# A change to a kernel

A Trainium2 kernel in raw Bass. Each change is traced through the code before it is run; then its result is given, and at the end why.

## The inputs

The reference program's inputs, by name, type and shape:

~~~text
L0_attn_x: float32 [8, 512, 128]
L0_attn_Wq: float32 [128, 128]
L0_attn_bq: float32 [128]
L0_attn_Wdown: float32 [128, 32]
L0_attn_bdown: float32 [32]
L0_attn_Wup: float32 [32, 256]
L0_attn_bup: float32 [256]
L0_attn_Wout: float32 [128, 128]
L0_attn_bout: float32 [128]
L0_ffn_ln1_weight: float32 [128]
L0_ffn_ln1_bias: float32 [128]
L0_ffn_ln2_weight: float32 [128]
L0_ffn_ln2_bias: float32 [128]
L0_ffn_qkv_weight: float32 [192, 128]
L0_ffn_proj_weight: float32 [128, 128]
L0_ffn_router_weight: float32 [128, 8]
L0_ffn_moe_w1: float32 [8, 128, 256]
L0_ffn_moe_w2: float32 [8, 256, 128]
~~~

## The kernel

This version passes the check below. Parts that the changes do not touch are left out, as marked.

~~~python
from contextlib import ExitStack
import numpy as np
import concourse.bass as bass
from concourse import mybir
F32 = mybir.dt.float32
BF16 = mybir.dt.bfloat16
U32 = mybir.dt.uint32
ALU = mybir.AluOpType
ACT = mybir.ActivationFunctionType
AX_X = mybir.AxisListType.X
P = 128
S, T, D = 8, 512, 128
TT = T // P
NT = S * TT
H, HD = 16, 8
LAT = 32
G, QH = 4, 4
GW = (QH + 2) * HD
QKV = G * GW
E, FF, TOPK = 8, 256, 2
FH = FF // P
CAP = int(np.ceil(S * T * TOPK / E * 1.25))
CT = CAP // P
SLOTS = E * CAP
HALVES = NT * E // P
EPS = 1e-5
# ... lines 27 to 44 stand in the diff
    slots_d = nc.dram_tensor("slot_rows", (SLOTS + S * T * TOPK, ROW), F32, kind="Internal").ap()
    expert_d = nc.dram_tensor("expert_rows", (SLOTS + TOPK * CAP, D), F32, kind="Internal").ap()
    with ExitStack() as ctx:
        def sb(name, shape, dt=F32):
            return ctx.enter_context(nc.sbuf_tensor(name, shape, dt))
        def ps(name, shape, dt=F32):
            return ctx.enter_context(nc.psum_tensor(name, shape, dt))
        def sem(name):
            return ctx.enter_context(nc.semaphore(name))
        def room(of, at, *shape):
            n = int(np.prod(shape))
            names = [f"a{k}" for k in range(len(shape))]
            return of[:, at:at + n].rearrange(f"p ({' '.join(names)}) -> p {' '.join(names)}", **dict(zip(names, shape)))
        first = dict(identf=identf, ln1w=ln1w, wqkv=wqkv, ln1b=ln1b, wrouter=wrouter, ln2w=ln2w)
        later = dict(wdown=wdown, bdown=bdown, wq=wq, bq=bq, wupk=wupk, wupv=wupv, wproj=wproj, ln2b=ln2b,
                     wout=wout, bout=bout.rearrange("(o d) -> o d", o=1), ones1=ones1, rev8=rev8, ebase=ebase, dump=dump, tri=tri, allones=allones, earlier=earlier)
        sizes = dict(identf=[P, P], ln1w=[P, 1], ln1b=[P, 1], wqkv=[P, QKV], wdown=[P, LAT], bdown=[LAT, 1], wq=[P, D], bq=[1, D],
# ... lines 62 to 68 stand in the diff
        m33 = sb("m33", [LAT + 1, P])
        eps = sb("eps", [P, 2])
        xn_all = sb("xn_all", [P, TT, S, D])
        rows_all = sb("rows_all", [P, TT * S * ROW])
        block_q = room(rows_all, 0, TT, G, S, QH * HD)
        block_kv = sb("block_kv", [P, TT, S, ZQ - D])
        z2x = room(rows_all, 0, TT, S, ROW)
        xr = room(rows_all, 0, S, TT, D)
        qkv_h = sb("qkv_h", [P, 3, S, TT * D])
        q_all, k_all, v_all = (qkv_h[:, i] for i in range(3))
        prod = sb("prod", [P, 6 * H * H * HD])
        prodA, prodB, prodC = (room(prod, i * 2 * H * H * HD, 2, H * H * HD) for i in range(3))
        zeros = room(prodC[:, 1, :], 0, 1, ROW)
        score = sb("score", [P, 2, TT * H * H])
        hmax = sb("hmax", [P, 2, TT * H])
        hsum = sb("hsum", [P, 2, TT * H])
        stat = sb("stat", [P, NT, 6])
        rows_of = "mean spread dev dev_z inv inv_z off off_z dif sq ratio mean2 dev2 inv2 off2".split()
# ... lines 87 to 94 stand in the diff
        less0, only0 = room(flat, 7168, P), room(flat, 7296, P)
        wqkv_s, router_s = room(flat, 7424, QKV), room(flat, 7616, E)
        spread2, spread2b, wprojT = room(flat, 7680, P), room(flat, 7808, P), room(flat, 7936, P)
        rlog = room(flat, 8064, NT, E)
        rtmp = room(flat, 8320, NT, E)
        xe = room(flat, 0, 2, CT, ROW)
        xeT = room(flat, 2 * CT * ROW, CAP)
        hT = room(flat, 2 * CT * ROW + CAP, FH, CAP)
        ye = room(flat, 2 * CT * ROW + 3 * CAP, 2, CT, D)
        w1_sb = room(flat, 2 * CT * ROW + 5 * CAP, 2, FF)
        w2_sb = room(flat, 2 * CT * ROW + 5 * CAP + 2 * FF, 2, FH, D)
        yg = room(flat, 0, S, TT, TOPK, D)
        aoT = sb("aoT", [P, T])
        prodB_C = room(prod, 2 * H * H * HD, 4, H * H * HD)
        value_buf = [prodB_C[:, a, :] for a in range(TT)]
        UNIT = S * (S + 1) // 2 * QH * HD
        def from_key(kind, par, t):
            at = (t * S - t * (t - 1) // 2) * QH * HD
            return room(prod, (2 * kind + par) * 2 * UNIT, 2, UNIT)[:, :, at:at + (S - t) * QH * HD]
# ... lines 114 to 117 left out
        logit = sb("logit", [P, NT, E])
        best = sb("best", [P, TOPK, NT])
        onehot = room(flat, 2048, TOPK, NT, E)
        place = room(flat, 2560, NT, E)
        kept = room(flat, 2816, NT, E)
        placed = room(flat, 3072, TOPK, NT, E)
        tmp1 = sb("tmp1", [P, NT])
        slot = sb("slot", [P, TOPK, NT])
        other = sb("other", [P, TOPK, NT])
        gate = sb("gate", [P, TOPK, NT])
        ebase1 = sb("ebase1", [P, E])
        gate_e, to_e, none_e = sb("gate_e", [P, 2, CT]), sb("to_e", [P, 2, CT]), sb("none_e", [P, 2, CT])
        to_at = sb("to_at", [P, 2, CT], U32)
        tot16 = sb("tot16", [P, NT * E], BF16)
        mask16 = sb("mask16", [P, NT, E], BF16)
        scatter_at = sb("scatter_at", [P, TOPK, NT], U32)
        banks = ps("banks", [P, 8 * T])
        bank = [banks[:, i * T:(i + 1) * T] for i in range(8)]
        smax = bank[VALUE_BANK][:, S * G * HD:S * G * HD + 2 * S * QH].rearrange("p (l m) -> p l m", l=2)
        names = """first_in consts_in filled folds_made scaled_made wz_ready wz_kept lat_ready lat_kept wx_ready wx_kept
            router_made turned_w_kept router_ready router_kept wpx_kept
            moments spread_done dev_done off_done zb_done zb_part xn_done turned turn_kept piece_ready piece_kept ratio_done
# ... lines 140 to 146 stand in the diff
        x_in = [sem(f"x_in{i}") for i in range(TT)]
        w_in, ye_out, y_out = ([sem(f"{n}{i}") for i in range(2)] for n in ("w_in", "ye_out", "y_out"))
        moe_in = [sem(f"moe_in{i}") for i in range(S)]
        xe_in = [sem(f"xe_in{i}") for i in range(2 * 3)]
        block = ctx.enter_context(nc.Block())
        def wait_past(eng, name, count):
            if count > 0:
                eng.wait_ge(W[name] if isinstance(name, str) else name, count)
        n_first, n_consts = 16 * len(first), 16 * len(later)
# ... lines 156 to 158 left out
        def mrow(name, h, end=None):
            return mom[:, rows_of.index(name), h * S:(end or h + 1) * S]
        def turn_of(kind, h, g):
            k = TURNS.index((kind, h, g))
            return k + 1, bank[k % 2]
        def piece_of(kind, i, j):
# ... lines 165 to 173 stand in the diff
            return block_kv[:, h, t, 2 * par * 2 * HD:2 * (par + 1) * 2 * HD].rearrange("p (l w) -> p l w", l=2)[:, :, 0:HD]
        def block_value(h, par, t):
# ... lines 176 to 191 stand in the diff
                                         v.rearrange("p (g d) -> p g d", g=H).unsqueeze(1).broadcast_to([P, H, H, HD]), ALU.mult)
            return eng.tensor_tensor(value_buf[a].rearrange("p (h d g) -> p h d g", g=H, h=H),
                                     p.unsqueeze(2).broadcast_to([P, H, HD, H]),
                                     v.rearrange("p (d g) -> p d g", g=H).unsqueeze(1).broadcast_to([P, H, HD, H]), ALU.mult)
        @block.sync
        def _(sp):
            def load_x(h):
                sp.dma_start(xn_all[:, h], x.rearrange("s (a p) d -> p a s d", p=P)[:, h]).then_inc(x_in[h], 16)
            load_x(0)
            for n, src in first.items():
                sp.dma_start(C[n][:], src).then_inc(W["first_in"], 16)
            for h in range(1, TT):
                load_x(h)
            for n, src in later.items():
                sp.dma_start(C[n][:], src).then_inc(W["consts_in"], 16)
            sp.wait_ge(W["zero_done"], 1)
            for k in range(CT):
                sp.dma_start(slots_d[k * E * P:(k + 1) * E * P, :].rearrange("(p a) d -> p a d", p=P),
                             zeros.broadcast_to([P, E, ROW])).then_inc(W["zero_out"], 16)
            for s in range(S):
                sp.dma_start(expert_d[1 + s * E * P:1 + (s + 1) * E * P, :].rearrange("(p a) d -> p a d", p=P),
                             zeros[:, :, 0:D].broadcast_to([P, E, D])).then_inc(W["zero_rows"], 16)
            def load_weights(e):
                sp.dma_start(w1_sb[:, e % 2], w1[e]).then_inc(w_in[e % 2], 16)
                sp.dma_start(w2_sb[:, e % 2], w2[e].rearrange("(f p) d -> p f d", p=P)).then_inc(w_in[e % 2], 16)
            def load_rows(e):
                for q, (at, n) in enumerate(chunks):
                    sp.dma_start(xe[:, e % 2, at // P:(at + n) // P], slots_d[e * CAP + at:e * CAP + at + n, :]
                                 .rearrange("(a p) d -> p a d", p=P)).then_inc(xe_in[3 * (e % 2) + q], 16)
            load_weights(0)
# ... lines 222 to 228 stand in the diff
            for e in range(E - 2):
                sp.wait_ge(W["part_kept"], PARTS * e + 3)
                sp.wait_ge(W["told"], e + 1)
                load_rows(e + 2)
                sp.wait_ge(W["part_ready"], PARTS * (e + 1))
                load_weights(e + 2)
            for par in range(2):
                sp.wait_ge(ye_out[par], 16 * CT * (E // 2))
            for s in range(S):
                sp.dma_start(yg[:, s].rearrange("p a k d -> p a (k d)"),
                             expert_d[1 + s * T * TOPK:1 + (s + 1) * T * TOPK, :].rearrange("(a p k) d -> p a (k d)", p=P, k=TOPK)).then_inc(moe_in[s], 16)
            for s in range(S):
                if s < POOL_GATES:
                    sp.wait_ge(W["pool_res"], s + 1)
                else:
                    sp.wait_ge(W["res_done"], s - POOL_GATES + 1)
                sp.dma_start(out[s].rearrange("(a p) d -> p a d", p=P), xr[:, s]).then_inc(y_out[s % 2], 16)
            for par in range(2):
                sp.wait_ge(y_out[par], 16 * (S // 2))
        @block.vector
        def _(dve):
# ... lines 250 to 252 left out
            V.memset(eps[:, 1:2], EPS * EPS)
            V.memset(zb[:, :, :, 0:1], 1.0)
            V.memset(m33[LAT:LAT + 1], 0.0).then_inc(W["filled"], 1)
            V.memset(only0, 0.0)
# ... lines 257 to 263 stand in the diff
                dve.wait_ge(W[name], count[name])
            def rows_seen(h):
                for s in range(S):
                    i = V.bn_stats(stat[:, h * S + s, :], xn_all[:, h, s, :])
                i.then_inc(W["moments"], 1)
                count["moments"] += 1
            def spreads(h, end, mean, dev, done):
                J = slice(h * S, end * S)
                dve.wait_ge(W["moments"], count["moments"])
# ... lines 273 to 275 left out
                link("moments", V.tensor_tensor(sq, stat[:, J, 2], stat[:, J, 5], ALU.add))
                V.tensor_scalar(mean, mean, 0.5, None, ALU.mult)
                link("moments", V.tensor_tensor(dif, dif, dif, ALU.mult))
                V.scalar_tensor_tensor(dev, dif, float(D // 4), sq, ALU.mult, ALU.add).then_inc(W[done], 1)
            def scales(h, end, nth):
                dve.wait_ge(W["dev_done"], nth)
                at = rows_of.index("inv")
                J = slice(h * S, end * S)
                link("moments", V.reciprocal(mom[:, at:at + 2, J], mom[:, at - 2:at, J]))
# ... lines 285 to 299 left out
            def fold():
                dve.wait_ge(W["first_in"], n_first)
                V.tensor_scalar(keep[:], C["identf"][:, 0:1], -1.0, 1.0, ALU.mult, ALU.add)
                V.tensor_copy(only0[:, 0:1], C["ln1b"][:])
                V.tensor_scalar(less0, C["identf"][:], C["identf"][:, 0:1], None, ALU.subtract).then_inc(W["folds_made"], 1)
# ... lines 305 to 318 left out
            def scores_of_unit(u):
                par = u % 2
                wait_past(dve, "s_diff", u)
                wait_past(dve, "pv_prod", u - 1)
                for t in reversed(range(S)):
# ... lines 324 to 330 left out
                V.tensor_tensor(sc2[par], sc, smax.unsqueeze(3).broadcast_to([P, 2, S * QH, S]), ALU.subtract).then_inc(W["s_diff"], 1)
            def values_of_unit(u):
                h, par = u // 2, u % 2
                dve.wait_ge(W["s_exp"], u + 1)
                wait_past(dve, "unit_kept", u - 1)
# ... lines 336 to 343 left out
                i.then_inc(W["pv_prod"], 1)
                dve.wait_ge(W["s_sum"], u + 1)
                V.reciprocal(ssum[par], ssum[par]).then_inc(W["s_rsum"], 1)
            def keep_unit(u):
# ... lines 348 to 352 left out
                for l in range(2):
                    at = (2 * par + l) * QH * HD
# ... lines 355 to 357 left out
                i.then_inc(W["unit_kept"], 1)
# ... lines 359 to 362 left out
            def residual(h):
                dve.wait_ge(W["piece_kept"], piece_of("qkv", h, 0)[0])
                J = slice(h * S, (h + 1) * S)
                V.tensor_tensor(rlog[:, J], block_kv[:, h, :, QKV - D:], mrow("ratio", h).unsqueeze(2).broadcast_to([P, S, E]), ALU.mult).then_inc(W["row_of_logits"], 1)
# ... lines 367 to 370 left out
                i.then_inc(W["h1_done"], 1)
# ... lines 372 to 375 left out
                i.then_inc(W["proj_read"], 1)
                dve.wait_ge(W["h1_done"], h + 1)
# ... lines 378 to 380 left out
            def centred(h, end):
                J = slice(h * S, end * S)
                dve.wait_ge(W["router_kept"], 1)
                dve.wait_ge(W["proj_read"], end)
                step(V.tensor_tensor(rtmp[:, J], wide(mrow("mean2", h, end)), each(router[:, 0:E], (end - h) * S), ALU.mult))
                step(V.tensor_tensor(rtmp[:, J], rlog[:, J], rtmp[:, J], ALU.subtract))
            def choices(h, end, nth):
                J, n = slice(h * S, end * S), (end - h) * S
# ... lines 389 to 395 left out
                for k in range(TOPK):
# ... lines 397 to 400 left out
                    step(V.tensor_tensor(t8, t8, each(C["rev8"][:], n), ALU.mult))
# ... lines 402 to 419 left out
            V.tensor_scalar(ebase1[:], C["ebase"][:], 1.0, None, ALU.add)
# ... lines 421 to 426 left out
            dump = C["dump"][:].rearrange("p (k n) -> p k n", k=TOPK)
# ... lines 428 to 448 left out
            step(V.tensor_tensor(flat_ne(placed), flat_ne(onehot), kept.rearrange("p n e -> p (n e)").unsqueeze(1).broadcast_to([P, TOPK, NT * E]), ALU.mult))
            step(V.tensor_reduce(slot[:], placed, AX_X, ALU.add))
            step(V.tensor_scalar(other[:], slot[:], 0.0, None, ALU.is_equal))
            step(V.scalar_tensor_tensor(placed[:, 0, 0:TOPK * NT // E].rearrange("p n e -> p (n e)").rearrange("p (k n) -> p k n", k=TOPK), dump, 1.0, other[:], ALU.add, ALU.mult))
            behind = placed[:, 0, 0:TOPK * NT // E].rearrange("p n e -> p (n e)").rearrange("p (k n) -> p k n", k=TOPK)
            V.scalar_tensor_tensor(scatter_at[:], slot[:], -1.0, behind, ALU.add, ALU.add).then_inc(W["index_done"], 1)
# ... lines 455 to 465 stand in the diff
                src = rows(score[:, s % 2])
                own(V.tensor_reduce(hmax[:, s % 2], src, AX_X, ALU.max))
                V.tensor_tensor(src, src, hmax[:, s % 2].unsqueeze(2).broadcast_to([P, TT * H, H]), ALU.subtract).then_inc(W["row_diff"], 1)
            def totals(s):
                dve.wait_ge(W["row_exp"], s + 1)
# ... lines 471 to 483 stand in the diff
                    dve.wait_ge(W["pv_summed"], 2 * PE_PV.index(s) + 2)
                    src = bank[HEAD_BANK]
                else:
                    src = k_all[:, s]
                V.tensor_tensor(k_all[:, s].rearrange("p (m d) -> p m d", d=HD), src.rearrange("p (m d) -> p m d", d=HD),
                                hsum[:, s % 2].unsqueeze(2).broadcast_to([P, TT * H, HD]), ALU.mult).then_inc(W["ao_done"], 1)
            def gated(s):
                dve.wait_ge(W["silu_done"], s + 1)
                dve.wait_ge(W["attn_done"], s + 1)
                V.tensor_tensor(v_all[:, s, :], v_all[:, s, :], q_all[:, s, :], ALU.mult).then_inc(W["gate_done"], 1)
                dve.wait_ge(W["gate_done"], s - POOL_GATES + 1)
                dve.wait_ge(W["tail_in"], 16)
                V.tensor_tensor(xr[:, s], xr[:, s], v_all[:, s, :].rearrange("p (a d) -> p a d", a=TT), ALU.add).then_inc(W["res_done"], 1)
# ... lines 497 to 500 left out
            for s in range(S):
# ... lines 502 to 505 left out
                if s - 1 in PE_PV:
# ... lines 507 to 510 left out
                if s not in PE_PV:
                    normalize(s)
            for s in range(POOL_GATES, S):
                gated(s)
        @block.tensor
        def _(pe):
            M = nc.tensor
            def turn(kind, h, g, src):
                k, dst = turn_of(kind, h, g)
                wait_past(pe, "turn_kept", k - 2)
                for a in range(TT):
                    i = M.transpose(dst[:, a * P:(a + 1) * P], src[:, g * TT + a, :], C["identf"][:])
# ... lines 523 to 527 left out
            M.matmul(bank[5][:, 0:QKV], less0, wqkv_s, start=True, stop=False)
            M.matmul(bank[5][:, 0:QKV], only0, C["wqkv"][:], start=False, stop=True)
            M.matmul(bank[5][:, QKV:ZQ], less0, router_s, start=True, stop=True).then_inc(W["wz_ready"], 1)
# ... lines 531 to 535 left out
            def project_rows(h, pieces):
                for j in pieces:
                    k, dst = piece_of("qkv", h, j)
                    pe.wait_ge(W["turn_kept"], turn_of("z", h, j // 2)[0])
                    wait_past(pe, "piece_kept", bank_free(k - 1))
                    for i in range(2):
                        m = M.matmul(dst[:, i * ZQ:(i + 1) * ZQ], zT[:, h % 2, (2 * j + i) * P:(2 * j + i + 1) * P], wz[:], start=True, stop=True)
                    m.then_inc(W["piece_ready"], 1)
# ... lines 544 to 551 left out
            M.matmul(bank[5][0:LAT, 0:D], C["wdown"][:], less0, start=True, stop=True)
            M.transpose(bank[5][:, D:2 * D], C["wproj"][:], C["identf"][:]).then_inc(W["lat_ready"], 1)
            M.matmul(bank[6][:, 0:D], less0, C["wq"][:], start=True, stop=False)
            M.matmul(bank[6][:, 0:D], C["identf"][0:1, :], C["bq"][:], start=False, stop=True)
            pe.wait_ge(W["lat_kept"], 1)
            M.matmul(bank[6][:, D:2 * D], m33[:], C["wupk"][:], start=True, stop=True)
            M.matmul(bank[6][:, 2 * D:3 * D], m33[:], C["wupv"][:], start=True, stop=True).then_inc(W["wx_ready"], 1)
            pe.wait_ge(W["router_made"], 1)
            M.matmul(bank[7][:, 0:E], spread2, C["wrouter"][:], start=True, stop=True)
            M.matmul(bank[7][:, E:2 * E], spread2b, C["wrouter"][:], start=True, stop=True)
            pe.wait_ge(W["turned_w_kept"], 1)
            M.matmul(bank[7][:, 2 * E:3 * E], wprojT, router_s, start=True, stop=True).then_inc(W["router_ready"], 1)
# ... lines 564 to 567 left out
            def value_sums(u):
                par = u % 2
                pe.wait_ge(W["piece_kept"], S)
                pe.wait_ge(W["pv_prod"], u + 1)
                wait_past(pe, "unit_kept", u)
                total = bank[SUM_BANK].rearrange("p (l m d) -> p l m d", l=2, d=HD)
                for t in range(S):
                    i = M.matmul(total[:, :, t * QH:, :], C["identf"][:], from_key(1, par, t).rearrange("p l (m d) -> p l m d", d=HD),
                                 start=(t == 0), stop=(t == S - 1))
                i.then_inc(W["pv_ready"], 1)
            def turn_block(h):
                pe.wait_ge(W["unit_kept"], 2 * h + 2)
                for g in range(2):
                    turn("b", h, g, block_out[:, h % 2])
            def project_block(h):
                if h == 0:
                    pe.wait_ge(W["wpx_kept"], 1)
                    pe.wait_ge(W["wx_kept"], 1)
                wait_past(pe, "proj_read", h)
                wait_past(pe, "h1_done", h)
                for b, lo, hi in PROJ_GROUPS:
                    pe.wait_ge(W["turn_kept"], turn_of("b", h, 0 if hi <= TT else 1)[0])
# ... lines 590 to 604 stand in the diff
            turn_normed(0)
            turn_twice_normed(3)
            turn_block(0)
            value_sums(2)
            project_block(0)
# ... lines 610 to 617 left out
            value_sums(5)
            turn_normed(3)
            turn_block(2)
            value_sums(6)
            project_block(2)
# ... lines 623 to 628 stand in the diff
            for h in range(HALVES):
                i = M.matmul(bank[1][:, h * P:(h + 1) * P], mask[:, h * P:(h + 1) * P], C["allones"][:], start=True, stop=True)
            i.then_inc(W["tot_ready"], 1)
            M.matmul(bank[0][:, 0:NT * E], C["tri"][:], mask, start=True, stop=False)
            pe.wait_ge(W["tot_kept"], 1)
            for h in range(HALVES):
                i = M.matmul(bank[0][:, 0:NT * E], tot16[:, h * P:(h + 1) * P], C["earlier"][:, h * NT * E:(h + 1) * NT * E],
                             start=False, stop=(h == HALVES - 1))
            i.then_inc(W["pos_ready"], 1)
            def expert(e):
                par = e % 2
                def free(k):
                    if PARTS * e + k >= BANKS:
                        pe.wait_ge(W["part_kept"], PARTS * e + k - BANKS + 1)
                    return bank[k % BANKS]
                for q in range(3):
                    dst = free(q)
                    pe.wait_ge(xe_in[3 * par + q], 16 * (e // 2 + 1))
                    for a in range(4 * q, min(4 * q + 4, CT)):
                        i = M.transpose(dst[:, (a % 4) * P:(a % 4 + 1) * P], xe[:, par, a, 2:2 + D], C["identf"][:])
                    i.then_inc(W["part_ready"], 1)
                pe.wait_ge(w_in[par], 32 * (e // 2 + 1))
                for f in range(FH):
                    for m, (at, n) in enumerate(chunks):
                        dst = free(3 + 3 * f + m)
                        pe.wait_ge(W["part_kept"], PARTS * e + m + 1)
                        M.matmul(dst[:, 0:n], w1_sb[:, par, f * P:(f + 1) * P], xeT[:, at:at + n],
                                 start=True, stop=True).then_inc(W["part_ready"], 1)
                for q in range(3):
                    dst = free(3 + 3 * FH + q)
                    pe.wait_ge(W["part_kept"], PARTS * e + 3 + 3 * (FH - 1) + q + 1)
                    for a in range(4 * q, min(4 * q + 4, CT)):
                        for f in range(FH):
                            i = M.matmul(dst[:, (a % 4) * P:(a % 4 + 1) * P], hT[:, f, a * P:(a + 1) * P],
                                         w2_sb[:, par, f, :], start=(f == 0), stop=(f == FH - 1))
                    i.then_inc(W["part_ready"], 1)
            def sum_values(s, p):
                n = PE_PV.index(s)
                pe.wait_ge(W["pv_made"], 2 * n + p + 1)
                wait_past(pe, "ao_done", PE_PV[n - 1] + 1 if n else 0)
                for g in range(H):
                    i = M.matmul(bank[HEAD_BANK][:, 2 * p * D:2 * (p + 1) * D].rearrange("p (a h d) -> p a h d", a=2, h=H), C["identf"][:],
                                 prodB_C[:, 2 * p:2 * p + 2].rearrange("p a (h g d) -> p g a h d", g=H, h=H)[:, g], start=(g == 0), stop=(g == H - 1))
                i.then_inc(W["pv_summed"], 1)
            def attention_out(s):
                pe.wait_ge(W["ao_done"], s + 1)
                wait_past(pe, "attn_done", s)
                for a in range(TT):
                    i = M.transpose(bank[OUT_BANK][:, a * P:(a + 1) * P], k_all[:, s, a * D:(a + 1) * D], C["identf"][:])
                i.then_inc(W["ao_ready"], 1)
                pe.wait_ge(W["aoT_done"], s + 1)
                M.matmul(bank[OUT_BANK].rearrange("p (a d) -> p a d", a=TT), C["ones1"][:], C["bout"][:].unsqueeze(1).broadcast_to([1, TT, D]), start=True, stop=False)
                for a in range(TT):
                    i = M.matmul(bank[OUT_BANK][:, a * D:(a + 1) * D], aoT[:, a * P:(a + 1) * P], C["wout"][:], start=False, stop=(a == TT - 1))
                i.then_inc(W["attn_ready"], 1)
            def tail_sum(s):
                wait_past(pe, "silu_done", s - BANKS + 1)
                dst = bank[s % BANKS].rearrange("p (a d) -> p a d", a=TT)
                M.matmul(dst, C["identf"][:], xn_all[:, :, s, :], start=True, stop=False)
                pe.wait_ge(moe_in[s], 16)
# ... lines 689 to 720 stand in the diff
            for s in range(POOL_GATES, S):
                tail_sum(s)
        @block.scalar
        def _(act):
            A = nc.scalar
# ... lines 726 to 738 left out
            def keep_turned(kind, h, g, dst):
                k, src = turn_of(kind, h, g)
                act.wait_ge(W["turned"], k)
                A.copy(dst[:, g * T:(g + 1) * T], src[:]).then_inc(W["turn_kept"], 1)
            def keep_z(h):
                if h >= 2:
                    act.wait_ge(W["piece_ready"], piece_of("qkv", h - 2, 0)[0])
                for g in range(2):
                    keep_turned("z", h, g, zT[:, h % 2])
            def keep_qkv(h, pieces):
                for j in pieces:
                    k, src = piece_of("qkv", h, j)
                    act.wait_ge(W["piece_ready"], k)
                    two = src[:, 0:2 * ZQ].rearrange("p (a c) -> p a c", a=2)
                    A.copy(block_q[:, h, :, 2 * j:2 * j + 2, :].rearrange("p g a c -> p a g c"), two[:, :, 0:D].rearrange("p a (g c) -> p a g c", g=G))
                    A.copy(block_kv[:, h, 2 * j:2 * j + 2, :], two[:, :, D:]).then_inc(W["piece_kept"], 1)
            def keep_normed(h):
                for g in range(2):
                    k, src = turn_of("x", h, g)
                    act.wait_ge(W["turned"], k)
                    A.activation(v_all[:, g * TT:(g + 1) * TT, h * D:(h + 1) * D], src[:].rearrange("p (s d) -> p s d", s=TT), ACT.Identity,
                                 bias=C["identf"][:, 0:1], scale=keep[:]).then_inc(W["turn_kept"], 1)
            def keep_block(h):
# ... lines 762 to 779 stand in the diff
                A.copy(bank[VALUE_BANK][:, 0:S * G * HD].rearrange("p (s g d) -> p s g d", s=S, g=G),
                       block_kv[:, h, :, 0:QKV - D].rearrange("p s (g w) -> p s g w", g=G)[:, :, :, HD:]).then_inc(W["v_placed"], 1)
            def exponentials_of_unit(u):
                act.wait_ge(W["s_diff"], u + 1)
# ... lines 784 to 800 left out
            A.activation(wqkv_s, C["wqkv"][:], ACT.Copy, scale=C["ln1w"][:])
            A.activation(router_s, C["wrouter"][:], ACT.Copy, scale=C["ln2w"][:]).then_inc(W["scaled_made"], 1)
            twice_normed(0)
            act.wait_ge(W["wz_ready"], 1)
            A.copy(wz[:, 0:D].rearrange("p (g c) -> p g c", g=G), bank[5][:, 0:QKV].rearrange("p (g c) -> p g c", g=G)[:, :, 0:QH * HD])
            A.copy(wz[:, D:QKV].rearrange("p (g c) -> p g c", g=G), bank[5][:, 0:QKV].rearrange("p (g c) -> p g c", g=G)[:, :, QH * HD:])
            A.copy(wz[:, QKV:], bank[5][:, QKV:ZQ]).then_inc(W["wz_kept"], 1)
# ... lines 808 to 823 left out
            A.copy(m33[0:LAT, 1:], bank[5][0:LAT, 1:D])
            A.copy(m33[0:LAT, 0:1], C["bdown"][:]).then_inc(W["lat_kept"], 1)
            A.activation(spread2, C["identf"][:], ACT.Identity, bias=C["ln2w"][:], scale=0.0)
            A.activation(spread2b, C["identf"][:], ACT.Identity, bias=C["ln2b"][:], scale=0.0).then_inc(W["router_made"], 1)
            A.copy(wprojT, bank[5][:, D:2 * D]).then_inc(W["turned_w_kept"], 1)
# ... lines 829 to 836 stand in the diff
            A.copy(wpx[:, D:], bank[7][:, 2 * E:3 * E]).then_inc(W["wpx_kept"], 1)
            exponentials_of_unit(2)
            keep_qkv(2, (1, 0))
            place_values(1)
# ... lines 841 to 859 left out
            exponentials_of_unit(7)
            keep_block(2)
            second_roots(0, TT - 1, 1)
            keep_block(TT - 1)
# ... lines 864 to 869 stand in the diff
            A.activation(gate[:, 1, :], tmp1[:], ACT.Exp).then_inc(W["route_exp"], 1)
            def exponentials(s):
                act.wait_ge(W["row_diff"], s + 1)
                A.activation(score[:, s % 2, :], score[:, s % 2, :], ACT.Exp, scale=SCALE).then_inc(W["row_exp"], 1)
            def expert(e):
                par = e % 2
                wait_past(act, "part_ready", PARTS * e)
                for m, (at, n) in enumerate(chunks):
                    act.wait_ge(W["part_ready"], PARTS * e + m + 1)
                    A.activation(xeT[:, at:at + n], bank[m % BANKS][:, 0:n], ACT.Identity, bias=C["ln2b"][:], scale=C["ln2w"][:]).then_inc(W["part_kept"], 1)
                for f in range(FH):
                    for m, (at, n) in enumerate(chunks):
                        k = 3 + 3 * f + m
                        act.wait_ge(W["part_ready"], PARTS * e + k + 1)
                        A.activation(hT[:, f, at:at + n], bank[k % BANKS][:, 0:n], ACT.Gelu_apprx_tanh).then_inc(W["part_kept"], 1)
                act.wait_ge(W["gate_known"], e + 1)
                wait_past(act, ye_out[par], 16 * CT * (e // 2))
                for q in range(3):
                    k = 3 + 3 * FH + q
                    act.wait_ge(W["part_ready"], PARTS * e + k + 1)
                    for a in range(4 * q, min(4 * q + 4, CT)):
                        i = A.activation(ye[:, par, a, :], bank[k % BANKS][:, (a % 4) * D:(a % 4 + 1) * D], ACT.Copy, scale=gate_e[:, par, a:a + 1])
                    i.then_inc(W["part_kept"], 1)
            def keep_attention(s):
                act.wait_ge(W["ao_ready"], s + 1)
                wait_past(act, "attn_ready", s)
                A.copy(aoT[:], bank[OUT_BANK]).then_inc(W["aoT_done"], 1)
                act.wait_ge(W["attn_ready"], s + 1)
                A.copy(q_all[:, s, :], bank[OUT_BANK]).then_inc(W["attn_done"], 1)
            def gates(s):
# ... lines 900 to 914 stand in the diff
            for e in range(E):
                expert(e)
                if e in OUT_AFTER:
# ... lines 918 to 929 stand in the diff
            for s in range(POOL_GATES, S):
                gates(s)
        @block.gpsimd
        def _(pool):
            Q = nc.gpsimd
            def key_products(u):
# ... lines 936 to 938 left out
                for t in reversed(range(S)):
                    pool.wait_ge(W["piece_kept"], piece_of("qkv", h, t // 2)[0])
                    Q.tensor_tensor(from_key(0, par, t).rearrange("p l (m d) -> p l m d", d=HD), q[:, :, t * QH:],
                                    block_key(h, par, t).unsqueeze(2).broadcast_to([P, 2, (S - t) * QH, HD]), ALU.mult).then_inc(W["qk_prod"], 1)
# ... lines 943 to 953 left out
            def read_slots(e):
# ... lines 955 to 964 left out
                Q.tensor_tensor(none_e[:, par], none_e[:, par], C["dump"][:, par * NT:par * NT + CT], ALU.mult).then_inc(W["to_known"], 1)
# ... lines 966 to 979 left out
            for s in range(POOL_GATES):
                pool.wait_ge(W["silu_done"], s + 1)
                pool.wait_ge(W["attn_done"], s + 1)
                Q.tensor_tensor(v_all[:, s, :], v_all[:, s, :], q_all[:, s, :], ALU.mult).then_inc(W["pool_gate"], 1)
                pool.wait_ge(W["pool_gate"], s + 1)
                Q.tensor_tensor(xr[:, s], xr[:, s], v_all[:, s, :].rearrange("p (a d) -> p a d", a=TT), ALU.add).then_inc(W["pool_res"], 1)
def kernel(L0_attn_x, L0_attn_Wq, L0_attn_bq, L0_attn_Wdown, L0_attn_bdown, L0_attn_Wup, L0_attn_bup, L0_attn_Wout,
# ... lines 987 to 991 left out
    wup = np.concatenate([np.asarray(L0_attn_Wup), np.asarray(L0_attn_bup)[None]]).reshape(LAT + 1, H, 2, HD)
    col = lambda v: np.asarray(v).reshape(-1, 1)
    own = np.ascontiguousarray
    freq = (1.0 / 10000.0 ** (np.arange(0, HD, 2, dtype=np.float32) / np.float32(HD))).astype(np.float32)
    angle = (np.arange(T, dtype=np.float32)[:, None] * freq).reshape(TT, P, 1, 1, HD // 2).transpose(1, 0, 2, 3, 4)
    table = lambda first, second: own(np.broadcast_to(np.concatenate([first, second], 3), (P, TT, H, 2, HD // 2)), np.float32).reshape(P, TT * D)
    bf16 = ml_dtypes.bfloat16
    token = np.arange(NT)[None, None, :] * P + np.arange(P)[:, None, None]
    arrays = dict(
        x=np.asarray(L0_attn_x), wq=np.asarray(L0_attn_Wq), bq=np.asarray(L0_attn_bq)[None], wdown=np.asarray(L0_attn_Wdown),
        bdown=col(L0_attn_bdown), wupk=own(wup[:, :, 0].reshape(LAT + 1, D)), wupv=own(wup[:, :, 1].transpose(0, 2, 1)).reshape(LAT + 1, D),
# ... lines 1003 to 1008 left out
        earlier=own(np.kron(np.triu(np.ones((NT, NT), np.float32), 1), np.eye(E, dtype=np.float32))
                    .reshape(HALVES, P, NT * E).transpose(1, 0, 2)).reshape(P, -1).astype(bf16),
        tri=np.triu(np.ones((P, P), np.float32), 1).astype(bf16), allones=np.ones((P, P), bf16),
# ... lines 1012 to 1021 left out
~~~

## The check

Each version is built for the chip and then run in the instruction-level simulator with its race detector on. The run must end, and the outputs must be finite and agree with the reference within bounds. A version can fail by a data race, a semaphore race, a deadlock, NaN or inf, wrong values, a read of memory that it has not written, or a refusal by the build. The simulator fills memory that was never written with NaN and refuses most reads of bytes that still belong to an earlier tile.

## Change 1, to the kernel above

~~~diff
--- before.py
+++ after.py
@@ -27,18 +27,20 @@
 SCALE = float(1.0 / np.sqrt(np.float32(HD)))
 NEG = -3.0e38
 TURNS = [(kind, int(h), g) for kind, h in ("z0", "z1", "z2", "x0", "z3", "b0", "x1", "b1", "x2", "x3", "b2", "b3") for g in range(2)]
-PIECES = [("qkv", h, j) for h in range(TT) for j in reversed(range(S // 2))] + [("px", s, a) for s in range(S) for a in range(TT)]
+PIECES = [("qkv", h, j) for h in range(TT) for j in reversed(range(S // 2))]
 PIECE_BANK, VALUE_BANK, SUM_BANK = 2, 3, 4
 PROJ_GROUPS = [(5, 0, 3), (6, 3, 6), (7, 6, 8)]
 PQ = D + E
 ZQ = QKV + E
 PE_PV = [0, 1, 2]
-BANKS = 4
+Q_BANK = (2, 3, 2, 5, 3, 5, 3, 5)
+V_BANK = (4, 1, 4, 4, 6, 4, 6, 4)
+BANKS = 3
 HEAD_BANK, OUT_BANK = 6, 7
 ROW = D + 4
 FIRST, SECOND = slice(0, D + 2), slice(2, ROW)
-EXPONENTIAL_AFTER = {0: 3, 2: 4, 5: 5}
-OUT_AFTER = {0: 1, 1: 2, 4: 3, 6: 4}
+EXPONENTIAL_AFTER = {0: 3, 2: 4, 4: 5, 7: 6}
+OUT_AFTER = {0: 1, 2: 2, 3: 3, 5: 4}
 POOL_GATES = S - 2
 def build(nc, x, wq, bq, wdown, bdown, wupk, wupv, wout, bout, ln1w, ln1b, ln2w, ln2b,
           wqkv, wproj, wrouter, w1, w2, cos, sin, identf, ones1, tri, allones, rev8, ebase, dump, earlier, out):
@@ -62,7 +64,9 @@
                      wupk=[LAT + 1, D], wupv=[LAT + 1, D], wproj=[P, D],
                      ln2w=[P, 1], ln2b=[P, 1], wrouter=[P, E], wout=[P, D], bout=[1, D], ones1=[1, P], rev8=[P, E], ebase=[P, E],
                      dump=[P, TOPK * NT], tri=[P, P], allones=[P, P], earlier=[P, HALVES * NT * E])
-        C = {n: sb("c_" + n, sizes[n], BF16 if n in ("tri", "allones", "earlier") else F32) for n in [*first, *later]}
+        wx = sb("wx", [P, 4, D])
+        parts = dict(wq=wx[:, 0, :], wupk=wx[0:LAT + 1, 1, :], wupv=wx[0:LAT + 1, 2, :], bq=wx[0:1, 3, :])
+        C = {n: parts[n] if n in parts else sb("c_" + n, sizes[n], BF16 if n in ("tri", "allones", "earlier") else F32) for n in [*first, *later]}
         wz = sb("wz", [P, ZQ])
         keep = sb("keep", [P, 1])
         router = sb("router", [P, 2 * E])
@@ -87,8 +91,7 @@
         mom = sb("mom", [P, len(rows_of), NT])
         flat = sb("flat", [P, 8 * CAP])
         zb = room(flat, 0, 2, S, D)
-        wx = room(flat, 0, 4, D)
-        wpx = room(flat, 512, PQ)
+        wpx = room(flat, 10064, PQ)
         zT = room(flat, 2048, 2, S * P)
         bT = room(flat, 4096, S * P)
         block_out = room(flat, 5120, 2, S, D)
@@ -140,7 +143,7 @@
             qk_prod qk_score s_max s_diff s_exp s_sum s_rsum v_placed pv_prod pv_ready unit_kept
             proj_ready h1_done proj_read spread2_done dev2_done off2_done z2_done row_of_logits
             route diff_done route_exp mask_done tot_ready tot_kept pos_ready index_done zero_done zero_out zero_rows scattered
-            own row_diff row_exp pv_made pv_summed ao_done ao_ready aoT_done attn_ready attn_done
+            q_ready q_read k_ready k_kept v_ready v_read own row_diff row_exp pv_made pv_summed ao_done ao_ready aoT_done attn_ready attn_done
             part_ready part_kept told gate_known to_known
             tail_in tail_sum silu_done gate_done res_done pool_gate pool_res""".split()
         W = {n: sem(n) for n in names}
@@ -165,9 +168,7 @@
             k = PIECES.index((kind, i, j))
             return k + 1, bank[piece_bank(k)]
         def piece_bank(k):
-            if k < S:
-                return (PIECE_BANK, SUM_BANK)[k % 2]
-            return PIECE_BANK + (k % 2 if k >= PIECES.index(("px", 2, 0)) else 0)
+            return (PIECE_BANK, SUM_BANK)[k % 2] if k < S else PIECE_BANK
         def bank_free(k):
             return max([i + 1 for i in range(k) if piece_bank(i) == piece_bank(k)], default=0)
         def block_key(h, par, t):
@@ -176,16 +177,14 @@
             return block_kv[:, h, t, 2 * par * 2 * HD:2 * (par + 1) * 2 * HD].rearrange("p (l w) -> p l w", l=2)[:, :, HD:]
         def head_outside(s):
             return s in PE_PV
-        def columns(s):
-            return (1, False) if head_outside(s) else (0, True)
         def qk_product(eng, dst, s, a):
             at = slice(a * D, (a + 1) * D)
             return eng.tensor_tensor(dst.rearrange("p (h g d) -> p h g d", h=H, g=H),
-                                     q_all[:, s, at].rearrange("p (h d) -> p h d", d=HD).unsqueeze(2).broadcast_to([P, H, H, HD]),
+                                     bank[Q_BANK[s]][:, at].rearrange("p (h d) -> p h d", d=HD).unsqueeze(2).broadcast_to([P, H, H, HD]),
                                      k_all[:, s, at].rearrange("p (g d) -> p g d", d=HD).unsqueeze(1).broadcast_to([P, H, H, HD]), ALU.mult)
         def pv_product(eng, s, a):
             p = score[:, s % 2, a * H * H:(a + 1) * H * H].rearrange("p (h g) -> p h g", g=H)
-            v = v_all[:, s, a * D:(a + 1) * D]
+            v = bank[V_BANK[s]][:, a * D:(a + 1) * D]
             if head_outside(s):
                 return eng.tensor_tensor(value_buf[a].rearrange("p (h g d) -> p h g d", g=H, h=H),
                                          p.unsqueeze(3).broadcast_to([P, H, H, HD]),
@@ -222,7 +221,6 @@
             load_weights(1)
             sp.wait_ge(W["index_done"], 1)
             sp.wait_ge(W["scattered"], 16 * NT * TOPK)
-            sp.wait_ge(W["piece_ready"], len(PIECES))
             load_rows(0)
             load_rows(1)
             sp.dma_start(xr, x.rearrange("s (a p) d -> p (s a) d", p=P).rearrange("p (s a) d -> p s a d", a=TT)).then_inc(W["tail_in"], 16)
@@ -257,7 +255,7 @@
             dve.wait_ge(W["filled"], 1)
             V.memset(m33[LAT:LAT + 1, 0:1], 1.0)
             V.memset(sc, NEG).then_inc(W["filled"], 1)
-            count = {"moments": 0, "route": 0, "own": 0}
+            count = {"moments": 0, "route": 0, "own": 0, "q_read": 0, "v_read": 0}
             def link(name, ins):
                 ins.then_inc(W[name], 1)
                 count[name] += 1
@@ -455,11 +453,12 @@
             def own(ins):
                 link("own", ins)
             def pairs(s, p):
-                dve.wait_ge(W["piece_kept"], piece_of("px", s, 2 * p + 1)[0])
+                dve.wait_ge(W["q_ready"], s + 1)
+                dve.wait_ge(W["k_kept"], s + 1)
                 wait_past(dve, "own", count["own"])
                 for i in range(2):
                     m = qk_product(V, prodA[:, i, :], s, 2 * p + i)
-                own(m)
+                link("q_read", m)
                 own(V.tensor_reduce(score[:, s % 2, 2 * p * H * H:2 * (p + 1) * H * H], prodA.rearrange("p l (m d) -> p (l m) d", d=HD), AX_X, ALU.add))
             rows = lambda v: v.rearrange("p (m g) -> p m g", g=H)
             def differences(s):
@@ -471,13 +470,14 @@
                 own(V.tensor_reduce(hsum[:, s % 2], rows(score[:, s % 2]), AX_X, ALU.add))
                 own(V.reciprocal(hsum[:, s % 2], hsum[:, s % 2]))
             def values(s, p):
+                dve.wait_ge(W["v_ready"], s + 1)
                 wait_past(dve, "pv_summed", max([2 * n + p + 1 for n, i in enumerate(PE_PV) if i < s], default=0))
                 for a in (2 * p, 2 * p + 1):
                     m = pv_product(V, s, a)
                 if s in PE_PV:
                     m.then_inc(W["pv_made"], 1)
                     return
-                own(m)
+                link("v_read", m)
                 own(V.tensor_reduce(k_all[:, s, 2 * p * D:2 * (p + 1) * D], prodB_C[:, 2 * p:2 * p + 2].rearrange("p l (m g) -> p (l m) g", g=H), AX_X, ALU.add))
             def normalize(s):
                 if s in PE_PV:
@@ -590,15 +590,48 @@
                     for s in range(lo, hi):
                         i = M.matmul(bank[b][:, (s - lo) * PQ:(s - lo + 1) * PQ], bT[:, s * P:(s + 1) * P], wpx, start=True, stop=True)
                     i.then_inc(W["proj_ready"], 1)
-            def project_heads(s):
+            def project_heads(s, dst, block):
                 pe.wait_ge(W["wx_kept"], 1)
                 pe.wait_ge(W["turn_kept"], turn_of("x", TT - 1, s // TT)[0])
                 for a in range(TT):
-                    k, dst = piece_of("px", s, a)
-                    wait_past(pe, "piece_kept", bank_free(k - 1))
-                    first = columns(s)[0]
-                    M.matmul(dst[:, 0:3 * D], v_all[:, s, a * D:(a + 1) * D], wx[:, first:first + 3, :].rearrange("p b d -> p (b d)"),
-                             start=True, stop=True).then_inc(W["piece_ready"], 1)
+                    i = M.matmul(dst[:, a * D:(a + 1) * D], v_all[:, s, a * D:(a + 1) * D], wx[:, block, :], start=True, stop=True)
+                return i
+            def project_q(s):
+                earlier = [i for i in range(s) if Q_BANK[i] == Q_BANK[s]]
+                if earlier:
+                    pe.wait_ge(W["q_read"], 2 * earlier[-1] + 2)
+                elif Q_BANK[s] == PIECE_BANK:
+                    pe.wait_ge(W["piece_kept"], len(PIECES))
+                elif Q_BANK[s] == VALUE_BANK:
+                    pe.wait_ge(W["s_diff"], 2 * TT)
+                    pe.wait_ge(W["pv_prod"], 2 * TT)
+                else:
+                    pe.wait_ge(W["h1_done"], TT)
+                    pe.wait_ge(W["proj_read"], TT)
+                project_heads(s, bank[Q_BANK[s]], 0).then_inc(W["q_ready"], 1)
+            def project_k(s):
+                if s == 0:
+                    pe.wait_ge(W["h1_done"], TT)
+                    pe.wait_ge(W["proj_read"], TT)
+                wait_past(pe, "k_kept", s)
+                project_heads(s, bank[OUT_BANK], 1).then_inc(W["k_ready"], 1)
+            def v_read(s):
+                if s in PE_PV:
+                    pe.wait_ge(W["pv_made"], 2 * PE_PV.index(s) + 2)
+                else:
+                    pe.wait_ge(W["v_read"], 2 * [i for i in range(S) if i not in PE_PV].index(s) + 2)
+            def project_v(s):
+                earlier = [i for i in range(s) if V_BANK[i] == V_BANK[s]]
+                if earlier:
+                    v_read(earlier[-1])
+                elif V_BANK[s] == SUM_BANK:
+                    pe.wait_ge(W["unit_kept"], 2 * TT)
+                    pe.wait_ge(W["piece_kept"], len(PIECES))
+                elif V_BANK[s] == HEAD_BANK:
+                    pe.wait_ge(W["ao_done"], PE_PV[2] + 1)
+                else:
+                    pe.wait_ge(W["tot_kept"], 1)
+                project_heads(s, bank[V_BANK[s]], 3 if head_outside(s) else 2).then_inc(W["v_ready"], 1)
             value_sums(0)
             project_rows(2, (1, 0))
             value_sums(1)
@@ -623,6 +656,10 @@
             value_sums(7)
             turn_block(3)
             project_block(3)
+            project_q(0)
+            project_v(0)
+            project_q(1)
+            project_k(0)
             pe.wait_ge(W["mask_done"], 2)
             pe.wait_ge(W["turn_kept"], len(TURNS))
             mask = mask16[:].rearrange("p n e -> p (n e)")
@@ -689,32 +726,45 @@
                 for k in range(TOPK):
                     i = M.matmul(dst, C["identf"][:], yg[:, s, :, k, :], start=False, stop=(k == TOPK - 1))
                 i.then_inc(W["tail_sum"], 1)
-            pe.wait_ge(W["h1_done"], TT)
-            pe.wait_ge(W["proj_read"], TT)
-            pe.wait_ge(W["unit_kept"], 2 * TT)
-            for s in range(S):
-                project_heads(s)
+            project_v(1)
+            for s in range(1, S):
+                project_k(s)
+            project_q(2)
+            project_q(3)
             sum_values(0, 0)
             sum_values(0, 1)
+            project_v(2)
+            project_q(4)
+            pe.wait_ge(W["k_kept"], S)
             attention_out(0)
             sum_values(1, 0)
             sum_values(1, 1)
             pe.wait_ge(W["index_done"], 1)
-            pe.wait_ge(W["piece_kept"], len(PIECES))
+            pe.wait_ge(W["q_read"], 2 * 3)
             for e in range(E):
                 expert(e)
+                if e == 0:
+                    sum_values(2, 0)
+                    project_v(3)
+                    sum_values(2, 1)
                 if e in OUT_AFTER:
                     attention_out(OUT_AFTER[e])
                 if e == 0:
-                    sum_values(2, 0)
-                    sum_values(2, 1)
+                    project_q(5)
+                if e == 1:
+                    project_v(4)
+                if e == 2:
+                    project_q(6)
+                    project_v(5)
+                if e == 4:
+                    project_q(7)
+                    project_v(6)
             pe.wait_ge(W["part_kept"], PARTS * E)
-            for s in range(4):
+            project_v(7)
+            for s in range(3):
                 tail_sum(s)
             attention_out(5)
-            for p in range(2 if 6 in PE_PV else 0):
-                sum_values(6, p)
-            for s in range(4, POOL_GATES):
+            for s in range(3, POOL_GATES):
                 tail_sum(s)
             attention_out(6)
             attention_out(7)
@@ -762,18 +812,9 @@
                 wait_past(act, "proj_ready", 3 * h)
                 for g in range(2):
                     keep_turned("b", h, g, bT)
-            def keep_heads(s):
-                for a in range(TT):
-                    k, src = piece_of("px", s, a)
-                    act.wait_ge(W["piece_ready"], k)
-                    at = slice(a * D, (a + 1) * D)
-                    three = src[:, 0:3 * D].rearrange("p (b d) -> p b d", d=D)
-                    if columns(s)[1]:
-                        A.copy(qkv_h[:, 0:2, s, at], three[:, 1:3])
-                        i = A.copy(qkv_h[:, 2, s, at], three[:, 0])
-                    else:
-                        i = A.copy(qkv_h[:, :, s, at], three)
-                    i.then_inc(W["piece_kept"], 1)
+            def keep_k(s):
+                act.wait_ge(W["k_ready"], s + 1)
+                A.copy(k_all[:, s, :], bank[OUT_BANK]).then_inc(W["k_kept"], 1)
             def place_values(h):
                 act.wait_ge(W["piece_kept"], piece_of("qkv", h, 0)[0])
                 wait_past(act, "pv_prod", 2 * h)
@@ -829,8 +870,7 @@
             A.copy(wpx[:, 0:D], C["wproj"][:])
             act.wait_ge(W["wx_ready"], 1)
             three = bank[6][:, 0:3 * D].rearrange("p (b d) -> p b d", d=D)
-            A.copy(wx[:, 1:3, :], three[:, 0:2])
-            A.copy(wx[:, 0, :], three[:, 2])
+            A.copy(wx[:, 0:3, :], three)
             A.copy(wx[:, 3, :].rearrange("p (g d) -> p g d", d=HD), three[:, 2].rearrange("p (d g) -> p g d", d=HD)).then_inc(W["wx_kept"], 1)
             act.wait_ge(W["router_ready"], 1)
             A.copy(router[:], bank[7][:, 0:2 * E]).then_inc(W["router_kept"], 1)
@@ -864,6 +904,7 @@
             rows_of_slots(0)
             rows_of_slots(1)
             second_roots(TT - 1, TT, 2)
+            keep_k(0)
             act.wait_ge(W["tot_ready"], 1)
             A.copy(tot16[:], bank[1][:, 0:NT * E]).then_inc(W["tot_kept"], 1)
             act.wait_ge(W["diff_done"], 1)
@@ -900,15 +941,13 @@
                 act.wait_ge(W["tail_sum"], s + 1)
                 act.wait_ge(W["ao_done"], s + 1)
                 A.activation(v_all[:, s, :], bank[s % BANKS], ACT.Silu).then_inc(W["silu_done"], 1)
-            keep_heads(0)
+            keep_k(1)
             rows_of_slots(2)
-            keep_heads(1)
+            keep_k(2)
             rows_of_slots(3)
-            keep_heads(2)
-            keep_heads(3)
+            for s in range(3, S):
+                keep_k(s)
             exponentials(0)
-            for s in range(4, S):
-                keep_heads(s)
             exponentials(1)
             keep_attention(0)
             exponentials(2)
@@ -918,12 +957,11 @@
                     keep_attention(OUT_AFTER[e])
                 if e in EXPONENTIAL_AFTER:
                     exponentials(EXPONENTIAL_AFTER[e])
-            exponentials(6)
-            for s in range(4):
+            for s in range(3):
                 gates(s)
             keep_attention(5)
             exponentials(7)
-            for s in range(4, POOL_GATES):
+            for s in range(3, POOL_GATES):
                 gates(s)
             keep_attention(6)
             keep_attention(7)
~~~

### Trace

1. Hunks in order.
 - Constants: `PIECES` loses its "px" entries; `Q_BANK`, `V_BANK` are new; `BANKS` 4→3; `EXPONENTIAL_AFTER` and `OUT_AFTER` move.
 - `wx` becomes its own SBUF tensor, and wq, wupk, wupv, bq load into it; `wpx` moves to flat 10064.
 - Six semaphores: q_ready, q_read, k_ready, k_kept, v_ready, v_read.
 - `piece_bank` is simplified; the products read Q and V from PSUM; `columns` goes.
 - SP drops its `piece_ready` wait.
 - DVE: new waits in `pairs` and `values`.
 - PE: `project_q`, `project_k`, `project_v`, and a new order.
 - ACT: `keep_k` replaces `keep_heads`; `wx` is copied in a new block order.

2. Space. CAP = 1280, so flat holds 10240 floats. xe is 0–2640, xeT to 3920, hT to 6480, ye to 9040, w1 to 9552, w2 to 10064. `wpx` takes 10064–10200, clear of them and of every other printed room (the highest printed one, rtmp, ends at 8576). The four constants removed took 512 B per partition each, 2048 B together; `wx` takes 2048 B, so the total does not grow.

3. Could `wx` overwrite constants still needed? PE reads wq, bq, wupk, wupv in the matmuls ending with `.then_inc(W["wx_ready"], 1)`; ACT writes after `act.wait_ge(W["wx_ready"], 1)`. The Trainium skill (TensorE) says MATMULs complete in program order, so the last one's increment covers the others. PE's wait on `consts_in` is left out. Rows 33–127 of blocks 1 and 2 are unwritten until the copy, and the early matmuls read only rows 0–32.

4. Block meaning. `bank[6]` holds q, k, v in order, and `A.copy(wx[:, 0:3, :], three)` keeps it. Block 3 is v turned to (g d). `project_v` uses 3 for s in PE_PV, whose product reads `(g d)`, and 2 otherwise, whose product reads `(d g)`. Q uses 0 and K uses 1. The values agree.

5. Operand rules. `qk_product` takes q from PSUM and k from SBUF; `pv_product` takes score from SBUF and v from PSUM. VectorE allows one PSUM tensor input, and the printed callers pass `V`. Were GpSimd a caller it would be illegal, but no printed Pool line calls either.

6. The removed SP wait. It kept `load_rows` off flat 0–2640 until `wx` and `wpx` were read there. Neither lives there now. zb, zT, onehot and place remain; PE's reads of zb and zT precede pos_ready, and DVE's routing reads precede index_done, on which SP still waits. `xr` overwrites block_q and z2x; `scattered` still guards that.

7. First use of each bank.
 - Q0 in bank 2 waits `piece_kept` 16, all of PIECES.
 - V0 in bank 4 waits unit_kept 8 and piece_kept 16.
 - Q1 in bank 3 waits s_diff 8 (smax read) and pv_prod 8 (placed values read).
 - K0 in bank 7 and Q3 in bank 5 wait h1_done 4 and proj_read 4.
 - V1 in bank 1 waits tot_kept.
 - V4 in bank 6 waits ao_done 3, which follows `normalize(2)`, the last HEAD_BANK reader.

8. Reuse. Q2 waits q_read 2, Q4 4, Q5 8, Q6 10, Q7 12: each is twice (previous user + 1). V2 waits pv_made 2 and V3 pv_made 6; V5 waits v_read 2, V6 v_read 4, V7 v_read 6. Those match s = 0, 2, 3, 4, 5, the previous users of banks 4 and 6. The increment rides on the second product of each p, and `link` counts it once.

9. Do experts collide with Q or V in banks 0–2? Bank 1 holds V1 until pv_made 4, and `sum_values(1, 1)` waits exactly 2·1+1+1 = 4 before the experts. Bank 2's last Q is s = 2, and `pe.wait_ge(W["q_read"], 2 * 3)` covers it. Bank 0 held positions, and index_done closes that.

10. BANKS = 3 with the 12 part_ready increments per expert that the code prints: 12 mod 3 = 0, so local `k % BANKS` matches the running number across experts (PARTS itself is left out). The f loop needs part_kept 12e+3f+m+1, and the last group needs 12e+7+q, equal to its explicit wait. ACT produces these in order. `tail_sum(3)` waits silu_done 1, `tail_sum(6)` 4: bank s%3 was then read by gates(s−3).

11. Could PE, ACT and DVE wait in a cycle early on? ACT's `keep_k(0)` needs K0, which needs residual(3) and nothing after it on ACT. Then PE issues K1–K7, each needing only k_kept; ACT's rows_of_slots(2), (3) stand between. `exponentials(0)` follows; the score chain gives pv_made 1, 2. Q4 needs pairs(1): Q1, K1 are ready. `attention_out(0)` waits k_kept 8, so OUT_BANK is free of K. Part of the DVE head loop is left out; both pairs(s+1) before totals(s), and strictly one head at a time, are tried below.

12. Middle trips. Before expert 0, ACT runs exponentials(2), which needs pairs(2); Q2 is issued before. After expert 0: `sum_values(2, 0)` needs V2 and row_exp 3; V3 needs pv_made 6, and values(2,1) waits only pv_summed 4, already reached. Exponentials(3) needs Q3. After expert 2, V5 needs values(3), with row_exp 4 from after expert 0 and V3 present. After expert 4, Q7 needs pairs(5), with Q5 present, and V6 needs values(4), with row_exp 5 from after expert 2. No wait points forward in either DVE order.

13. Last trips. `attention_out(4)` after expert 5 needs row_exp 5. V7 needs values(5), row_exp 6 from after expert 4. Exponentials(6) after expert 7 needs Q6, issued after expert 2. ACT then runs gates 0–2, keep_attention(5), exponentials(7), gates 3–5; PE runs tails 0–2, out 5, tails 3–5, out 6, out 7. The orders match, and gates 6, 7 follow tails 6, 7.

14. v_all. It now keeps the normed rows until `gates(s)` writes them. Every gate follows its tail_sum, which stands after `project_v(7)` on PE, the last reader. k_all[:, 0] is written after PE has waited unit_kept 8, h1_done 4 and proj_read 4. Rooms in lines 114 to 117 are left out. q_all is first written by keep_attention.

15. PSUM written bits. Each projection is one start=True, stop=True matmul per 128 columns; clearing bits leaves neighbouring data intact, and nothing later accumulates onto the projected values, since each later group on those columns begins with its own start=True. Semaphore growth is six and each new one has a single incrementing engine, so no wait can be met by a foreign increment.

16. Weighing. No fault is found. The riskiest access is PE's expert write to bank 2 while DVE may still read Q2; `pe.wait_ge(W["q_read"], 2 * 3)` closes it. Remaining doubt lies in the omitted lines. The forecast is that the version passes.

Verdict before the run: it passes the check (chance of passing: 86 in 100).

### Result

The version passed the check. It also gave the right result on a Trainium2 chip.

## Why change 1 passed

A near version failed with a data race:

~~~text
PsumBankConflict: PSUM bank conflict (core 0): DVE READ(banks) and the earlier PE WRITE(banks) both use PSUM bank 4, partitions 0-31, and nothing orders them: the earlier instruction is PE instruction #68 and engine DVE is only synchronized with PE instructions through #64.
Prior Instruction I-1245 :  PE Matmult out=[dt.float32@banks_set+2248:[[4096, 128], [1, 200]]] in=[dt.float32@wz_set:[[200, 128], [1, 200]], dt.float32@flat_set+2176:[[10240, 128], [1, 128]]] start_tensor_calc=True stop_tensor_calc=True tile_size=(128, 128) tile_position=(0, 0)  update:S[piece_ready]++1
[cut]
~~~

From that version to this one:

~~~diff
--- before.py
+++ after.py
@@ -169,5 +169,5 @@
             return k + 1, bank[piece_bank(k)]
         def piece_bank(k):
-            return (PIECE_BANK, SUM_BANK)[k % 2]
+            return (PIECE_BANK, SUM_BANK)[k % 2] if k < S else PIECE_BANK
         def bank_free(k):
             return max([i + 1 for i in range(k) if piece_bank(i) == piece_bank(k)], default=0)
~~~

Until V0, bank 4 (`SUM_BANK`) serves two users: QKV pieces and the unit sums of `value_sums`. `return (PIECE_BANK, SUM_BANK)[k % 2] if k < S else PIECE_BANK` keeps them apart. Of 16 pieces, only odd ones among the first eight use bank 4, and `pe.wait_ge(W["piece_kept"], S)` in `value_sums` waits until all eight are copied. Later pieces stay in bank 2.

The near version alternated for every k. `project_rows(2, (1, 0))`, just after `value_sums(0)`, then put j = 0 (k = 11) in bank 4. Its waits are only `turn_kept` and `piece_kept`; none follows DVE's read of the sums. The message fits: output 2248 = 2048 + 200 is the second matmul in bank 4, and input 2176 = 2048 + 128 is `zT` block 1, hence j = 0 of an even h. #68 is four after #64, and `project_rows(2, (1, 0))` issues four matmuls, so the reader is likely `keep_unit(0)`, synchronized through `value_sums(0)`. Its reading lines are left out.

The PSUM rule, which the message applies, is that two engines need an order on a bank and quadrant; the Trainium skill (PSUM) adds that this holds even at different columns. The moved Q and V tiles have such orders, for example `pe.wait_ge(W["q_read"], 2 * 3)` before the experts.

The trace in hindsight. The forecast was right. Steps 7 to 9 decided it: first use, reuse and expert use of each bank, every count matching the code. The gap is coverage: step 1 calls `piece_bank` "simplified" and no later step tests its `k < S` against `value_sums`, which is what the near version broke. Step 7 covers bank 4 only from V0 onward. Steps 3, 10, 11 and 14 touch left-out lines and say so; the pass settles, for this schedule, the head-loop order of step 11 and the rooms of step 14. The chip gave the right result too.

To carry over. When a change rewrites which PSUM bank a running index selects, list every index that lands in a bank shared with another user, and find for each the wait that follows the other engine's last read.
